# A change to a kernel

A Trainium2 kernel in Tile for eight cores. Each change is traced through the code before it is run; then its result is given, and at the end why.

## The inputs

From the reference program:

~~~python
kernel_name = 'mk_sandwich_d2_jaxref_r8_bdbc2e'
~~~

The reference program's inputs, by name, type and shape, before any split over the cores:

~~~text
L0_attn_hidden_states: bfloat16 [16, 256, 128]
L0_attn_Wq: bfloat16 [128, 128]
L0_attn_bq: bfloat16 [128]
L0_attn_Wk: bfloat16 [128, 128]
L0_attn_bk: bfloat16 [128]
L0_attn_Wv: bfloat16 [128, 128]
L0_attn_bv: bfloat16 [128]
L0_attn_Wo: bfloat16 [128, 128]
L0_attn_bo: bfloat16 [128]
L0_attn_ln_w: bfloat16 [128]
L0_attn_ln_b: bfloat16 [128]
L0_ffn_shared_w1: bfloat16 [512, 128]
L0_ffn_shared_w2: bfloat16 [128, 512]
L0_ffn_experts_w1: bfloat16 [8, 512, 128]
L0_ffn_experts_w2: bfloat16 [8, 128, 512]
L0_ffn_gate_w: bfloat16 [8, 128]
L1_attn_w_v: bfloat16 [128, 128]
L1_attn_b_v: bfloat16 [128]
L1_attn_w_wqk: bfloat16 [128, 256]
L1_attn_b_wqk: bfloat16 [256]
L1_attn_w_qk: bfloat16 [128, 256]
L1_attn_b_qk: bfloat16 [256]
L1_attn_w_out: bfloat16 [128, 128]
L1_attn_b_out: bfloat16 [128]
L1_attn_w_pos_embedding: bfloat16 [127]
L1_attn_pos_embedding: bfloat16 [511]
L1_ffn_Wr: bfloat16 [128, 16]
L1_ffn_Wg: bfloat16 [16, 128, 64]
L1_ffn_Wu: bfloat16 [16, 128, 64]
L1_ffn_Wd: bfloat16 [16, 64, 128]
L1_ffn_Sg: bfloat16 [128, 128]
L1_ffn_Su: bfloat16 [128, 128]
L1_ffn_Sd: bfloat16 [128, 128]
~~~

## The kernel

This version passes the check below.

~~~python
from itertools import zip_longest
import numpy as np
import concourse.bass as bass
import concourse.tile as tile
from concourse import mybir
F32 = mybir.dt.float32
BF = mybir.dt.bfloat16
ACT = mybir.ActivationFunctionType
OP = mybir.AluOpType
AX = mybir.AxisListType
PSUM = bass.MemoryType.PSUM
EPS = 1e-5
NB = 2
S = 256
D = 128
NH = 16
HD = 8
def input_shard_spec():
    eight = ("core_a", "core_b", "hbm")
    return {
        "L0_attn_hidden_states": (eight, None, None),
        "L0_ffn_experts_w1": (eight, None, None),
        "L0_ffn_experts_w2": (eight, None, None),
    }
def const_table():
    p = np.arange(128)
    bf = np.zeros((128, 384), np.float32)
    bf[p, p] = 1.0
    bf[0, 128:256] = 1.0
    bf[p, 256 + 127 - p] = 1.0
    words = (bf.view(np.uint32) >> 16).astype(np.uint16).view(np.float32)
    rest = np.zeros((128, 8), np.float32)
    rest[p, (p // HD) % 4] = 1.0
    rest[:, 4:6] = -0.5
    rest[:, 6] = EPS
    rest[:, 7] = EPS * EPS
    return np.concatenate([words, rest], axis=1)
class Net:
    def __init__(self, tc, ins, outs):
        self.tc, self.nc, self.outs = tc, tc.nc, outs
        self.starting, self.sides, self.rest, self.stT, self.loT = [], [], [None] * NB, [None] * NB, [None] * NB
        self.xT, self.G, self.CT, self.qk1 = [None] * NB, [None] * NB, [None] * NB, [None] * NB
        self.fill_from, self.xs, self.shift, self.fill = 3, [None] * NB, [None] * NB, []
        self.ins = {k: v[tuple(slice(None) for _ in v.shape)] for k, v in ins.items()}
    def load(self, cp):
        nc, ins = self.nc, self.ins
        t = lambda shape, dt, name: cp.tile(shape, dt, name=name)
        sync, act, gp = nc.sync, nc.scalar, nc.gpsimd
        self.x_bf = t([128, NB, 2, D], BF, "x_bf")
        xin = ins["L0_attn_hidden_states"]
        sync.dma_start(out=self.x_bf[:, 0], in_=xin[0].rearrange("(p i) d -> p i d", i=2))
        self.wqkv = t([128, 3, D], BF, "wqkv")
        self.cst = t([128, 200], F32, "cst")
        act.dma_start(out=self.cst[:], in_=nc.inline_tensor(const_table(), name="const_table")[:, :])
        self.lnwb = t([128, 2], BF, "lnwb")
        self.bqkv = t([128, 3 * D], BF, "bqkv")
        nc.vector.memset(self.bqkv[:], 0.0)
        sync.dma_start(out=self.lnwb[:, 0:1], in_=ins["L0_attn_ln_w"].unsqueeze(1))
        sync.dma_start(out=self.lnwb[:, 1:2], in_=ins["L0_attn_ln_b"].unsqueeze(1))
        for i, n in enumerate(("Wq", "Wk", "Wv")):
            sync.dma_start(out=self.wqkv[:, i], in_=ins["L0_attn_" + n][:, :])
        gp.dma_start(out=self.x_bf[:, 1], in_=xin[1].rearrange("(p i) d -> p i d", i=2))
        for i, n in enumerate(("bq", "bk", "bv")):
            sync.dma_start(out=self.bqkv[0:1, i * D:(i + 1) * D], in_=ins["L0_attn_" + n].unsqueeze(0))
        cb = self.cst[:].bitcast(BF)
        self.ident, self.row0, self.flip = cb[:, 0:128], cb[:, 128:256], cb[:, 256:384]
        self.maskf = self.cst[:, 192:196]
        self.nhalf = self.cst[:, 196:198]
        self.epsc = self.cst[:, 198:200]
        self.selm = t([128, 4, S], BF, "selm")
        gp.tensor_copy(self.selm[:], self.maskf.unsqueeze(2).broadcast_to([128, 4, S]))
        self.v1 = []
        for layer in range(2):
            row = []
            for b in range(NB):
                v = t([128, 2, NH, HD + 1], BF, f"v1_{layer}_{b}")
                gp.memset(v[:], 1.0)
                row.append(v)
            self.v1.append(row)
        self.vlh = [t([128, 2, NH, 2, HD + 1], BF, f"vlh{b}") for b in range(NB)]
        self.Cpad = [t([128, 2, 128], BF, f"Cpad{b}") for b in range(NB)]
        self.lnwbf = t([128, 2], F32, "lnwbf")
        nc.vector.tensor_copy(self.lnwbf[:], self.lnwb[:])
        self.bo = t([128, D], BF, "bo")
        sync.dma_start(out=self.bo[:], in_=ins["L0_attn_bo"].partition_broadcast(128))
        self.wo = t([128, D], BF, "wo")
        sync.dma_start(out=self.wo[:], in_=ins["L0_attn_Wo"][:, :])
        self.w1n = t([128, 2, 4, D], BF, "w1n")
        self.w2n = t([128, 2, 512], BF, "w2n")
        sync.dma_start(out=self.w1n[:, 0], in_=ins["L0_ffn_experts_w1"][0].rearrange("(p c) d -> p c d", c=4))
        sync.dma_start(out=self.w2n[:, 0], in_=ins["L0_ffn_experts_w2"][0])
        sync.dma_start(out=self.w1n[:, 1], in_=ins["L0_ffn_shared_w1"].rearrange("(p c) d -> p c d", c=4))
        sync.dma_start(out=self.w2n[:, 1], in_=ins["L0_ffn_shared_w2"][:, :])
        self.gw = t([128, D], BF, "gw")
        gp.memset(self.gw[:], 0.0)
        sync.dma_start(out=self.gw[0:8, :], in_=ins["L0_ffn_gate_w"][:, :])
        for b in range(NB):
            gp.memset(self.vlh[b][:], 0.0)
            gp.memset(self.Cpad[b][:], 0.0)
        self.selc = t([128, 8, 128], BF, "selc")
        gp.tensor_copy(self.selc[:].rearrange("p c (a f) -> p (c a) f", a=2), self.ident[:, 0:16].unsqueeze(2).broadcast_to([128, 16, 64]))
        self.wv1 = t([128, D], BF, "wv1")
        sync.dma_start(out=self.wv1[:], in_=ins["L1_attn_w_v"][:, :])
        self.wwqk = t([128, 2 * D], BF, "wwqk")
        sync.dma_start(out=self.wwqk[:], in_=ins["L1_attn_w_wqk"][:, :])
        self.wgqk = t([128, 2 * D], BF, "wgqk")
        sync.dma_start(out=self.wgqk[:], in_=ins["L1_attn_w_qk"][:, :])
        self.wout = t([128, D], BF, "wout")
        sync.dma_start(out=self.wout[:], in_=ins["L1_attn_w_out"][:, :])
        self.b1v = t([128, D], BF, "b1v")
        sync.dma_start(out=self.b1v[:], in_=ins["L1_attn_b_v"].partition_broadcast(128))
        self.b1o = t([128, D], BF, "b1o")
        sync.dma_start(out=self.b1o[:], in_=ins["L1_attn_b_out"].partition_broadcast(128))
        bq4 = t([128, 8], BF, "bq4")
        sync.dma_start(out=bq4[:, 0:2], in_=ins["L1_attn_b_wqk"].rearrange("(i p) -> p i", p=128))
        sync.dma_start(out=bq4[:, 2:4], in_=ins["L1_attn_b_qk"].rearrange("(i p) -> p i", p=128))
        sync.dma_start(out=bq4[:, 4:6], in_=ins["L1_attn_pos_embedding"][0:256].rearrange("(i p) -> p i", p=128))
        for h in range(2):
            sync.dma_start(out=bq4[h * 64:(h + 1) * 64, 6:7], in_=ins["L1_attn_w_pos_embedding"][0:64].unsqueeze(1))
        self.bq4r = bq4
        self.bq4 = t([128, 4], F32, "bq4f")
        self.posb = t([128, 3], F32, "posb")
        self.wr = t([128, 16], BF, "wr")
        sync.dma_start(out=self.wr[:], in_=ins["L1_ffn_Wr"][:, :])
        self.wg = t([128, 18, 64], BF, "wg")
        self.wu = t([128, 18, 64], BF, "wu")
        self.wd = t([128, 9, D], BF, "wd")
        for w, n, s in ((self.wg, "Wg", "Sg"), (self.wu, "Wu", "Su")):
            sync.dma_start(out=w[:, 16:18].rearrange("p a f -> p (a f)"), in_=ins["L1_ffn_" + s][:, :])
            sync.dma_start(out=w[:, 0:16], in_=ins["L1_ffn_" + n].rearrange("e d f -> d e f"))
        sync.dma_start(out=self.wd[:, 8], in_=ins["L1_ffn_Sd"][:, :])
        for h in range(2):
            sync.dma_start(out=self.wd[h * 64:(h + 1) * 64, 0:8],
                           in_=ins["L1_ffn_Wd"].rearrange("(c two) f d -> two f c d", two=2)[h])
        self.wt = [t([128, 2, 4, 128], BF, f"wt{e}") for e in range(2)]
        self.wall = t([128, 8, 2, 4, 128], BF, "wall")
        self.gwt = t([128, 8], BF, "gwt")
        self.rz = t([128, NB, 4, 32], F32, "rz")
        self.x1 = [t([128, 2, D], F32, f"xres{b}") for b in range(NB)]
    def prep_small(self):
        nc = self.nc
        ps = self.pp.tile([128, 128], BF, name="prep_ps", tag="ps1")
        nc.tensor.transpose(ps[:], self.gw[:], self.ident)
        nc.vector.tensor_copy(self.gwt[:], ps[:, 0:8])
        pf = self.pp.tile([128, 4], F32, name="flip_ps", tag="ps1")
        nc.tensor.matmul(pf[:, 0:3], self.flip, self.bq4r[:, 4:7], start=True, stop=True)
        nc.vector.tensor_copy(self.bq4[:], self.bq4r[:, 0:4])
        nc.vector.tensor_copy(self.posb[:, 0:1], pf[:, 1:2])
        nc.vector.tensor_copy(self.posb[:, 1:2], pf[:, 0:1])
        nc.vector.tensor_copy(self.posb[:, 2:3], pf[:, 2:3])
    def prep_w(self, e):
        nc = self.nc
        for half in range(2):
            ps = self.pp.tile([128, 4, 128], BF, name="prepw_ps", tag="ps1")
            for c in range(4):
                src = self.w2n[:, e].rearrange("p (q c) -> p c q", c=4)[:, c] if half else self.w1n[:, e, c]
                nc.tensor.transpose(ps[:, c], src, self.ident)
            nc.vector.tensor_copy(self.wt[e][:, half], ps[:])
    def prepare(self):
        yield 1.8
        self.prep_w(0)
        self.spread()
        yield 1.8
        self.prep_w(1)
        yield 1.8
        self.prep_small()
    def spread(self):
        with self.tc.collective(replica_groups=[list(range(8))], shared_outs=[self.wall[:]], sems=1) as cc:
            (recv,) = cc.sems
            flat = lambda a: a.rearrange("p a c q -> p (a c q)")
            cc.remote_dma_broadcast_einops(self.wall[:].rearrange("p r a c q -> p r (a c q)"), flat(self.wt[0][:]), remote_sem=recv, repeat="R p f -> S p R f")
            cc.wait_inc(recv, 16, acquire=[self.wall[:]])
    def weights(self, e, half):
        return self.wt[1][:, half] if e == 8 else self.wall[:, e, half]
    def stats(self, y, n, tag):
        nc, wp = self.nc, self.wp
        st = wp.tile([128, n, 6], F32, name="bnst", tag=tag + "st")
        mv = wp.tile([128, n, 2], F32, name="bnmv", tag=tag + "mv")
        for i in range(n):
            nc.vector.bn_stats(st[:, i], y[:, i])
        for i in range(n):
            nc.vector.bn_aggr(mv[:, i], st[:, i])
        return mv
    def rstd(self, mv, tag):
        nc, wp = self.nc, self.wp
        rs = wp.tile([128, 2], F32, name="rs", tag=tag + "rs")
        ve = wp.tile([128, 2], F32, name="ve", tag=tag + "ve")
        nc.vector.tensor_scalar(ve[:], mv[:, :, 1], EPS, None, OP.add)
        nc.gpsimd.tensor_tensor(rs[:], ve[:], self.nhalf, OP.pow)
        return rs
    def add_ln(self, b, y, x_in):
        nc, wp = self.nc, self.wp
        mv = self.stats(y, 2, "a")
        rs = self.rstd(mv, "a")
        for i in range(2):
            nc.vector.scalar_tensor_tensor(self.x1[b][:, i], y[:, i], rs[:, i:i + 1], x_in[:, i], OP.mult, OP.add)
        if self.shift[b] is None:
            self.shift[b] = wp.tile([128, 2], F32, name=f"shift{b}", bufs=1)
            nc.gpsimd.tensor_tensor(self.shift[b][:], mv[:, :, 0], rs[:], OP.mult)
        else:
            sh = wp.tile([128, 2], F32, name="sh", tag="sh")
            nc.gpsimd.tensor_tensor(sh[:], mv[:, :, 0], rs[:], OP.mult)
            nc.gpsimd.tensor_tensor(self.shift[b][:], self.shift[b][:], sh[:], OP.add)
    def ln(self, b):
        nc, wp = self.nc, self.wp
        mv = self.stats(self.x1[b], 2, "b")
        return mv, self.rstd(mv, "b")
    def attend(self, b, qT, kz, v1, bias=None, before=None, lag=3):
        nc = self.nc
        av = None
        todo = []
        state = {"first": True}
        def weigh(n):
            for kt, gp, jp, ex in todo[:n]:
                for gg in range(2):
                    for jj in range(2):
                        h = 4 * (2 * gp + gg) + 2 * jp + jj
                        for qt in range(2):
                            nc.tensor.matmul(av[:, qt, h], ex[:, gg, jj, qt * 128:(qt + 1) * 128], v1[:, kt, h],
                                             start=state["first"], stop=True, skip_group_check=True)
                            state["first"] = False
            del todo[:n]
        for c in range(8):
            kt, gp, jp = c // 4, c % 2, (c // 2) % 2
            sim = self.bp.tile([128, 2, 2, S], F32, name="sim", tag="big")
            for jj in range(2):
                for gg in range(2):
                    g, j = 2 * gp + gg, 2 * jp + jj
                    r = slice(32 * g, 32 * g + 32)
                    nc.tensor.matmul(sim[:, gg, jj], kz[r, j, kt * 128:(kt + 1) * 128], qT[r, :], start=True, stop=True)
            ex = self.wp.tile([128, 2, 2, S], BF, name="ex", tag="ex", bufs=6)
            nc.scalar.activation(ex[:], sim[:], ACT.Exp, bias=0.0 if bias is None else bias[:, kt:kt + 1])
            todo.append((kt, gp, jp, ex))
            if before is not None and c in before:
                before[c]()
            if c % 2 and c >= lag:
                if av is None:
                    av = self.pp.tile([128, 2, NH, HD + 1], F32, name="av", tag=f"ps{b}")
                weigh(2)
            yield 0.904
        self.rest[b] = lambda: (weigh(len(todo)), av)[1]
    def tick(self, dt):
        for side in self.sides:
            side[0] -= dt
        while self.sides:
            side = min(self.sides, key=lambda s: s[0])
            if side[0] > 0:
                break
            self.advance(side)
    def advance(self, side):
        with self.tc.high_priority(offset=400):
            dt = next(side[1], None)
        if dt is None:
            self.sides.remove(side)
        else:
            side[0] += dt
    def launch(self, gen):
        self.starting.append([0, gen])
    def run(self, main):
        for dt in main:
            self.tick(dt)
        for side in self.starting:
            self.sides.append(side)
            self.advance(side)
        self.starting = []
    def until(self, ready):
        while not ready():
            self.tick(max(0, min(s[0] for s in self.sides)))
    def normalise(self, av, rz, out):
        nc = self.nc
        nc.vector.reciprocal(rz, av[:, :, :, HD])
        nc.vector.tensor_tensor(out, av[:, :, :, 0:HD], rz.unsqueeze(3).broadcast_to([128, 2, NH, HD]), OP.mult)
    def transpose2(self, b, src, dst):
        nc = self.nc
        ps = self.pp.tile([128, 2, 128], BF, name="tp", tag=f"ps{b}")
        for i in range(2):
            nc.tensor.transpose(ps[:, i], src[:, i], self.ident)
        nc.vector.tensor_copy(dst, ps[:].rearrange("p i q -> p (i q)"))
    def start(self):
        nc, wp = self.nc, self.wp
        T = 4
        x = self.x_bf[:].rearrange("p b i d -> p (b i) d")
        st = wp.tile([128, T, 6], F32, name="st0", bufs=1)
        mv = wp.tile([128, T, 2], F32, name="mv0", bufs=1)
        rs = wp.tile([128, 2, T], F32, name="rs0", bufs=1)
        sd = wp.tile([128, 2, T], F32, name="sd0", bufs=1)
        dummy = wp.tile([128, 2], F32, name="dummy", bufs=1)
        nc.vector.memset(dummy[:], 0.0)
        nc.scalar.activation(dummy[:, 0:1], dummy[:, 1:2], ACT.Sqrt)
        self.L = wp.tile([128, T, D], F32, name="L", bufs=1)
        xi = wp.tile([128, T, D], BF, name="xi", bufs=1)
        self.qT0, self.kz0 = [None] * NB, [None] * NB
        def one(b):
            bs = slice(2 * b, 2 * b + 2)
            for i in (2 * b, 2 * b + 1):
                nc.vector.bn_stats(st[:, i], x[:, i])
                nc.vector.bn_aggr(mv[:, i], st[:, i])
            nc.scalar.activation(sd[:, 1, bs], mv[:, bs, 1], ACT.Sqrt, bias=self.epsc[:, 1:2], scale=1.0 + EPS)
            nc.scalar.activation(sd[:, 0, bs], mv[:, bs, 1], ACT.Sqrt, bias=self.epsc[:, 0:1])
            nc.vector.reciprocal(rs[:, 1, bs], sd[:, 1, bs])
            for i in (2 * b, 2 * b + 1):
                nc.vector.tensor_scalar(xi[:, i], x[:, i], mv[:, i, 0:1], rs[:, 1, i:i + 1], OP.subtract, OP.mult)
            yield
            xps = self.pp.tile([128, 2, 128], BF, name="xps", tag=f"ps{b}")
            for i in range(2):
                nc.tensor.transpose(xps[:, i], xi[:, 2 * b + i], self.ident)
            xT = wp.tile([128, S], BF, name="xT0")
            nc.vector.tensor_scalar(xT[:], xps[:].rearrange("p i q -> p (i q)"), self.lnwbf[:, 0:1], self.lnwbf[:, 1:2], OP.mult, OP.add)
            yield
            ss = wp.tile([128, 2, 32], F32, name="ss0")
            qk = wp.tile([128, 2, 2 * D], BF, name="qk0")
            qkv = self.bp.tile([128, 2, 512], F32, name="qkvps", tag="big")
            pss = [qkv[:, i, 0:3 * D] for i in range(2)]
            for i in range(2):
                nc.tensor.matmul(pss[i], self.row0, self.bqkv[:], start=True, stop=False)
            for i in range(2):
                nc.tensor.matmul(pss[i], xT[:, i * 128:(i + 1) * 128], self.wqkv[:].rearrange("p a d -> p (a d)"), start=False, stop=True)
            for i in range(2):
                sq = wp.tile([128, 2 * D], F32, name="sq0")
                nc.scalar.activation(sq[:], pss[i][:, 0:2 * D], ACT.Square)
                nc.vector.reduce_sum(ss[:, i], sq[:].rearrange("p (h d) -> p h d", d=HD), axis=AX.X)
            nrm = wp.tile([128, 2, 32], F32, name="nrm0")
            rn = wp.tile([128, 2, 32], F32, name="rn0")
            nc.scalar.activation(nrm[:], ss[:], ACT.Sqrt)
            nc.vector.reciprocal(rn[:], nrm[:])
            for i in range(2):
                nc.vector.scalar_tensor_tensor(qk[:, i].rearrange("p (h d) -> p h d", d=HD), rn[:, i].unsqueeze(2).broadcast_to([128, 32, HD]), 1e12,
                                               pss[i][:, 0:2 * D].rearrange("p (h d) -> p h d", d=HD), OP.min, OP.mult)
            for i in range(2):
                nc.scalar.copy(self.v1[0][b][:, i, :, 0:HD], pss[i][:, 2 * D:].rearrange("p (h d) -> p h d", d=HD))
            yield
            tps = self.pp.tile([128, 2, 2, 128], BF, name="qkT", tag=f"ps{b}")
            for a in range(2):
                for i in range(2):
                    nc.tensor.transpose(tps[:, a, i], qk[:, i, a * D:(a + 1) * D], self.ident)
            qT = wp.tile([128, S], BF, name=f"qT0_{b}", bufs=1)
            kz = wp.tile([128, 4, S], BF, name=f"kz0_{b}", bufs=1)
            nc.scalar.copy(qT[:], tps[:, 0].rearrange("p i q -> p (i q)"))
            kT = tps[:, 1].rearrange("p i q -> p (i q)")
            nc.vector.tensor_tensor(kz[:], kT.unsqueeze(1).broadcast_to([128, 4, S]), self.selm[:], OP.mult)
            self.qT0[b], self.kz0[b] = qT, kz
        for _ in zip_longest(*(one(b) for b in range(NB))):
            pass
        gp = nc.gpsimd
        nm = wp.tile([128, T], F32, name="nm0", bufs=1)
        self.Lh = wp.tile([128, T, D], BF, name="Lh", bufs=1)
        self.Ll = wp.tile([128, T, D], BF, name="Ll", bufs=1)
        nc.vector.reciprocal(rs[:, 0], sd[:, 0])
        gp.tensor_scalar(nm[:], mv[:, :, 0], -1.0, None, OP.mult)
        for i in range(T):
            gp.tensor_scalar(self.L[:, i], x[:, i], nm[:, i:i + 1], rs[:, 0, i:i + 1], OP.add, OP.mult)
            gp.tensor_tensor(self.L[:, i], self.L[:, i], self.bo[:], OP.add)
            gp.tensor_copy(self.Lh[:, i], self.L[:, i])
            gp.tensor_tensor(self.Ll[:, i], self.L[:, i], self.Lh[:, i], OP.subtract)
    def settle(self, b, stage, name):
        wp = self.wp
        yield 1.8
        av = self.rest[b]()
        st = wp.tile([128, 2, NH, HD], BF, name=f"state{name}", tag="state")
        self.normalise(av, self.rz[:, b, stage].rearrange("p (q h) -> p q h", q=2), st[:])
        yield 1.9
        sT = wp.tile([128, S], BF, name=f"stateT{name}", tag="stateT")
        self.transpose2(b, st[:].rearrange("p q h d -> p q (h d)"), sT[:])
        self.stT[b] = sT
        yield 0.7
    def l0_step(self, b, step):
        yield from self.attend(b, self.qT0[b], self.kz0[b], self.v1[0][b])
        self.launch(self.l0_after1(b) if step == 0 else self.l0_after2(b))
    def l0_after1(self, b):
        self.qT0[b] = None
        yield from self.settle(b, 0, "1")
        self.qT0[b] = self.stT[b]
    def l0_after2(self, b):
        nc = self.nc
        yield from self.settle(b, 1, "2")
        sT = self.stT[b]
        ops = self.pp.tile([128, 2, D], F32, name="ops", tag=f"ps{b}")
        for i in range(2):
            nc.tensor.matmul(ops[:, i], self.ident, self.Lh[:, 2 * b + i], start=True, stop=False)
            nc.tensor.matmul(ops[:, i], self.ident, self.Ll[:, 2 * b + i], start=False, stop=False)
            nc.tensor.matmul(ops[:, i], sT[:, i * 128:(i + 1) * 128], self.wo[:], start=False, stop=True)
        self.add_ln(b, ops, self.x_bf[:, b])
        yield from self.normed_T(b, True)
        self.l0_gate(b)
    def normed_T(self, b, split):
        nc, wp = self.nc, self.wp
        mv, rs = self.ln(b)
        hi = wp.tile([128, 2, D], BF, name="xhi", tag="xhi")
        xT = wp.tile([128, S], BF, name="xTn", tag="xTn")
        for i in range(2):
            nc.vector.tensor_scalar(hi[:, i], self.x1[b][:, i], mv[:, i, 0:1], rs[:, i:i + 1], OP.subtract, OP.mult)
        if split:
            nm = wp.tile([128, 2], F32, name="nmx", tag="nmx")
            xn = wp.tile([128, 2, D], F32, name="xn", tag="xn")
            nc.gpsimd.tensor_scalar(nm[:], mv[:, :, 0], -1.0, None, OP.mult)
            for i in range(2):
                nc.gpsimd.tensor_scalar(xn[:, i], self.x1[b][:, i], nm[:, i:i + 1], rs[:, i:i + 1], OP.add, OP.mult)
        yield 5.0 if split else 6.0
        ps = self.pp.tile([128, 2, 128], BF, name="xnps", tag=f"ps{b}")
        for i in range(2):
            nc.tensor.transpose(ps[:, i], hi[:, i], self.ident)
        if not split:
            nc.vector.tensor_copy(xT[:].rearrange("p (q i) -> p i q", i=2), ps[:])
            self.xT[b] = xT
            yield 0.7
            return
        nc.vector.tensor_copy(xT[:], ps[:].rearrange("p i q -> p (i q)"))
        self.xT[b] = xT
        lo = wp.tile([128, 2, D], BF, name="xlo", tag="xlo")
        loT = wp.tile([128, S], BF, name="xloT", tag="xloT")
        nc.vector.tensor_tensor(lo[:], xn[:], hi[:], OP.subtract)
        yield 0.9
        self.transpose2(b, lo, loT[:])
        self.loT[b] = loT
        yield 0.7
    def gate_logits(self, b, w, n):
        nc = self.nc
        ps = self.pp.tile([128, 2, n], F32, name="glps", tag=f"ps{b}")
        for i in range(2):
            for a, x in enumerate((self.xT[b], self.loT[b])):
                nc.tensor.matmul(ps[:, i], x[:, i * 128:(i + 1) * 128], w[:], start=(a == 0), stop=(a == 1))
        return ps
    def l0_gate(self, b):
        nc, wp = self.nc, self.wp
        lg = self.gate_logits(b, self.gwt, 8)
        m8 = wp.tile([128, 2, 8], F32, name="m8", tag="m8")
        mid = wp.tile([128, 2], F32, name="mid", tag="mid")
        th = wp.tile([128, 2, 8], F32, name="th8", tag="th8")
        G = wp.tile([128, 2, 8], F32, name="G", tag="G")
        for i in range(2):
            nc.vector.max(m8[:, i], lg[:, i])
        nc.vector.tensor_tensor(mid[:], m8[:, :, 0], m8[:, :, 1], OP.add)
        nc.vector.tensor_scalar(mid[:], mid[:], -0.5, None, OP.mult)
        for i in range(2):
            nc.scalar.activation(th[:, i], lg[:, i], ACT.Tanh, bias=mid[:, i:i + 1])
        nc.vector.tensor_scalar(th[:], th[:], 0.5, 0.5, OP.mult, OP.add)
        for i in range(2):
            nc.vector.scalar_tensor_tensor(G[:, i], lg[:, i], m8[:, i, 1:2], th[:, i], OP.is_ge, OP.mult)
        self.G[b] = G
    def l0_ffn(self, b):
        nc, wp = self.nc, self.wp
        xT = self.xT[b]
        acc = wp.tile([128, 2, D], F32, name="facc", tag="facc")
        todo = []
        def down(e, hs, yp):
            for i in range(2):
                for c in range(4):
                    nc.tensor.matmul(yp[:, i], hs[:, c, i * 128:(i + 1) * 128], self.weights(e, 1)[:, c], start=(c == 0), stop=(c == 3))
            if e == 8:
                nc.vector.tensor_copy(acc[:], yp[:])
            else:
                for i in range(2):
                    nc.vector.scalar_tensor_tensor(acc[:, i], yp[:, i], self.G[b][:, i, e:e + 1], acc[:, i], OP.mult, OP.add)
        for n, e in enumerate((8, 0, 1, 2, 3, 4, 5, 6, 7, None, None)):
            if e is not None:
                hp = self.fp.tile([128, 4, S], F32, name="hp", tag="hp")
                for c in range(4):
                    nc.tensor.matmul(hp[:, c], self.weights(e, 0)[:, c], xT[:], start=True, stop=True)
                hs = wp.tile([128, 4, S], BF, name="hs", tag="hs", bufs=4)
                nc.scalar.activation(hs[:], hp[:], ACT.Silu)
                todo.append((e, hs))
            if n > 1:
                yp = self.fp.tile([128, 2, D], F32, name="yp", tag="yp")
                if todo[0][0] != 8:
                    self.until(lambda: self.G[b] is not None)
                down(*todo.pop(0), yp)
            yield 1.07
        self.xT[b] = None
        self.launch(self.l1_pre(b, acc))
    def l1_pre(self, b, acc):
        nc, wp = self.nc, self.wp
        self.add_ln(b, acc, self.x1[b][:])
        yield from self.normed_T(b, False)
        xT = self.xT[b]
        v1, vlh = self.v1[1][b], self.vlh[b]
        qT, kz = [None, None], [None, None]
        for a, w in ((1, self.wwqk), (0, self.wgqk)):
            bi = 2 if a == 0 else 0
            pq = self.pp.tile([128, 2, S], F32, name="pq", tag=f"ps{b}")
            for c in (1, 0):
                nc.tensor.matmul(pq[:, c], w[:, c * D:(c + 1) * D], xT[:], start=True, stop=True)
            kb = wp.tile([128, S], BF, name="kb", tag=f"kb{a}")
            nc.vector.tensor_scalar(kb[:], pq[:, 1], self.bq4[:, bi + 1:bi + 2], None, OP.add)
            q = wp.tile([128, S], BF, name="q1", tag=f"q1{a}")
            nc.vector.tensor_scalar(q[:], pq[:, 0], self.bq4[:, bi:bi + 1], None, OP.add)
            k = wp.tile([128, 4, S], BF, name="k1", tag=f"k1{a}")
            nc.vector.tensor_tensor(k[:], kb[:].unsqueeze(1).broadcast_to([128, 4, S]), self.selm[:], OP.mult)
            qT[a], kz[a] = q, k
            if a == 1:
                yield 1.2
            if a == 1:
                vp = self.pp.tile([128, 2, D], F32, name="v1ps", tag=f"ps{b}")
                for i in range(2):
                    nc.tensor.matmul(vp[:, i], xT[:, i * 128:(i + 1) * 128], self.wv1[:], start=True, stop=True)
                for i in range(2):
                    nc.vector.tensor_tensor(v1[:, i, :, 0:HD], vp[:, i].rearrange("p (h d) -> p h d", d=HD),
                                            self.b1v[:].rearrange("p (h d) -> p h d", d=HD), OP.add)
                for hf in range(2):
                    hs = slice(hf * 64, (hf + 1) * 64)
                    nc.gpsimd.tensor_copy(vlh[hs, :, :, hf], v1[hs])
                yield 0.9
        self.qk1[b] = (qT, kz)
    def l1_attn(self, b):
        nc, wp = self.nc, self.wp
        qT, kz = self.qk1[b]
        v1, vlh = self.v1[1][b], self.vlh[b]
        exs = []
        for gp in range(2):
            sim = self.bp.tile([128, 2, 2, 4, 64], F32, name="wsim", tag="big")
            for i in range(2):
                for j in range(4):
                    for gg in range(2):
                        for hf in range(2):
                            r = slice(32 * (2 * gp + gg), 32 * (2 * gp + gg) + 32)
                            w0 = i * 128 + hf * 64
                            nc.tensor.matmul(sim[hf * 64:(hf + 1) * 64, gg, i, j], kz[1][r, j, w0:w0 + 64], qT[1][r, w0:w0 + 64],
                                             start=True, stop=True)
            ex = wp.tile([128, 2, 2, 4, 64], BF, name="wex", tag="wex")
            nc.scalar.activation(ex[:], sim[:], ACT.Exp, bias=self.posb[:, 2:3], scale=HD ** -0.5)
            exs.append(ex)
            yield 1.0
        wT = wp.tile([128, S], BF, name="wT", tag="wT")
        wst = wp.tile([128, 2, NH, HD], BF, name="wst", tag="wst")
        def weigh():
            wav = self.pp.tile([128, NH, 2, HD + 1], F32, name="wav", tag=f"ps{b}")
            for gp in range(2):
                for i in range(2):
                    for gg in range(2):
                        for j in range(4):
                            h = 4 * (2 * gp + gg) + j
                            nc.tensor.matmul(wav[64 * i:64 * i + 64, h], exs[gp][:, gg, i, j], vlh[:, i, h].rearrange("p a d -> p (a d)"),
                                             start=(gp + gg + j == 0), stop=True, skip_group_check=True)
            rzw = self.rz[:, b, 3].rearrange("p (f h) -> p h f", f=2)
            nc.vector.reciprocal(rzw, wav[:, :, :, HD])
            nc.vector.tensor_tensor(wst[:].rearrange("p f h d -> p h f d"), wav[:, :, :, 0:HD], rzw.unsqueeze(3).broadcast_to([128, NH, 2, HD]), OP.mult)
        def turn():
            wps = self.pp.tile([128, 2, 128], BF, name="wtp", tag=f"ps{b}")
            for f in range(2):
                nc.tensor.transpose(wps[:, f], wst[:, f].rearrange("p h d -> p (h d)"), self.ident)
            nc.vector.tensor_copy(wT[:].rearrange("p (i f q) -> p f i q", i=2, f=2), wps[:].rearrange("p f (i q) -> p f i q", i=2))
        yield from self.attend(b, qT[0], kz[0], v1, bias=self.posb, before={1: weigh, 4: turn}, lag=5)
        self.xT[b] = None
        self.launch(self.l1_after(b, wT))
    def l1_after(self, b, wT):
        nc, wp = self.nc, self.wp
        yield from self.settle(b, 2, "3")
        sT = self.stT[b]
        ops = self.pp.tile([128, 2, D], F32, name="ops1", tag=f"ps{b}")
        for i in range(2):
            nc.tensor.matmul(ops[:, i], self.row0, self.b1o[:], start=True, stop=False)
            for a, z in enumerate((wT, sT)):
                nc.tensor.matmul(ops[:, i], z[:].rearrange("p (q i) -> p i q", i=2)[:, i], self.wout[:], start=False, stop=(a == 1))
        self.add_ln(b, ops, self.x1[b][:])
        yield from self.normed_T(b, True)
        yield from self.l1_gate(b)
    def l1_gate(self, b):
        nc, wp = self.nc, self.wp
        lg = self.gate_logits(b, self.wr, 16)
        m8 = wp.tile([128, 2, 8], F32, name="m8b", tag="m8")
        nm = wp.tile([128, 2], F32, name="nm", tag="nm")
        th = wp.tile([128, 2, 16], F32, name="th16", tag="th16")
        zs = wp.tile([128, 2], F32, name="zs", tag="zs")
        mk = wp.tile([128, 2, 16], F32, name="mk", tag="mk")
        C = self.Cpad[b]
        for i in range(2):
            nc.vector.max(m8[:, i], lg[:, i])
        nc.vector.tensor_scalar(nm[:], m8[:, :, 0], -0.5, None, OP.mult)
        for i in range(2):
            nc.scalar.activation(th[:, i], lg[:, i], ACT.Tanh, bias=nm[:, i:i + 1], scale=0.5)
        for i in range(2):
            nc.vector.tensor_scalar(mk[:, i], lg[:, i], m8[:, i, 1:2], None, OP.is_ge)
        nc.vector.tensor_scalar(th[:], th[:], -0.5, 0.5, OP.mult, OP.add)
        nc.vector.reciprocal(th[:], th[:])
        nc.vector.tensor_scalar(th[:], th[:], -1.0, None, OP.add)
        nc.vector.reduce_sum(zs[:], th[:], axis=AX.X)
        nc.vector.tensor_tensor(mk[:], mk[:], th[:], OP.mult)
        nc.vector.reciprocal(zs[:], zs[:])
        nc.vector.tensor_tensor(C[:, :, 0:16], mk[:], zs[:].unsqueeze(2).broadcast_to([128, 2, 16]), OP.mult)
        yield 3.0
        CT = wp.tile([128, S], BF, name="CT", tag="CT")
        self.transpose2(b, C, CT[:])
        self.CT[b] = CT
    def l1_ffn(self, b, mine):
        nc, wp = self.nc, self.wp
        xT = self.xT[b]
        p = wp.tile([128, 9, S], BF, name="p1", tag="p1")
        h = wp.tile([128, 8, S], BF, name="h1", tag="h1")
        for (c0, c1) in ((8, 9), (0, 2), (2, 4), (4, 6), (6, 8)):
            n = c1 - c0
            gu = self.bp.tile([128, 2, 2, S], F32, name="gu", tag="big")
            for a, w in enumerate((self.wg, self.wu)):
                for c in range(c0, c1):
                    nc.tensor.matmul(gu[:, a, c - c0], w[:, 2 * c:2 * c + 2].rearrange("p a f -> p (a f)"), xT[:], start=True, stop=True)
            sg = wp.tile([128, 2, S], BF, name="sg", tag="sg", bufs=3)
            nc.scalar.activation(sg[:, 0:n], gu[:, 0, 0:n], ACT.Silu)
            nc.vector.tensor_tensor(p[:, c0:c1], gu[:, 1, 0:n], sg[:, 0:n], OP.mult)
            yield 0.6
        self.until(lambda: self.CT[b] is not None)
        CT = self.CT[b]
        cb = [self.bp.tile([128, 4, S], F32, name="cb", tag="big") for _ in range(2)]
        cs = wp.tile([128, 4, S], BF, name="cs", tag="cs")
        yp = self.bp.tile([128, 2, 512], F32, name="yp1", tag="big")
        def down(c, src):
            for i in range(2):
                nc.tensor.matmul(yp[:, i, 0:D], src[:, i * 128:(i + 1) * 128], self.wd[:, c], start=(c == 8), stop=(c == 7))
        for q, c in ((0, 0), (1, 0), (0, 2), (1, 2)):
            for d in range(c, c + 2):
                nc.tensor.matmul(cb[q][:, d], self.selc[:, 4 * q + d], CT[:], start=True, stop=True)
            if q:
                nc.scalar.copy(cs[:, c:c + 2], cb[q][:, c:c + 2])
        down(8, p[:, 8])
        for q, c in ((0, 0), (0, 2), (1, 0), (1, 2)):
            nc.vector.tensor_tensor(h[:, 4 * q + c:4 * q + c + 2], (cs if q else cb[0])[:, c:c + 2], p[:, 4 * q + c:4 * q + c + 2], OP.mult)
        for c in range(8):
            down(c, h[:, c])
        yp = yp[:, :, 0:D]
        mv = self.stats(yp, 2, "a")
        rs = self.rstd(mv, "a")
        yield 0.5
        t = wp.tile([128, 2, D], F32, name="lnt2", tag="lnt")
        sh = wp.tile([128, 2], F32, name="sh2", tag="sh")
        nc.gpsimd.tensor_tensor(sh[:], mv[:, :, 0], rs[:], OP.mult)
        nc.gpsimd.tensor_tensor(sh[:], self.shift[b][:], sh[:], OP.add)
        for i in range(2):
            nc.vector.scalar_tensor_tensor(t[:, i], yp[:, i], rs[:, i:i + 1], self.x1[b][:, i], OP.mult, OP.add)
        for i in range(2):
            nc.vector.tensor_scalar(mine[:, i], t[:, i], sh[:, i:i + 1], None, OP.subtract)
def kernel(tc, ins, outs):
    nc = tc.nc
    out = outs[0]
    net = Net(tc, ins, outs)
    with tc.sbuf_pool(name="const", bufs=1) as cp:
        net.load(cp)
        mine = cp.tile([128, NB, 2, D], BF, name="mine")
        every = [cp.tile([128, 8, 2 * D], BF, name=f"every{b}") for b in range(NB)]
        with tc.sbuf_pool(name="work", bufs=2) as wp, tc.psum_pool(name="ps", bufs=1) as pp:
            net.wp, net.pp = wp, pp
            order = tc.manual_schedule(engines={mybir.EngineType.PE})
            with tc.psum_pool(name="big", bufs=3) as bp:
                net.bp = bp
                order.__enter__()
                net.start()
                net.sides.append([0, net.prepare()])
                for step in range(2):
                    for b in range(NB):
                        net.until(lambda: net.qT0[b] is not None)
                        net.run(net.l0_step(b, step))
            with tc.psum_pool(name="ffn", bufs=2, reuse_waits="tile") as fp:
                net.fp = fp
                for b in range(NB):
                    net.until(lambda: net.xT[b] is not None)
                    net.run(net.l0_ffn(b))
            with tc.psum_pool(name="big1", bufs=3, reuse_waits="tile") as bp:
                net.bp = bp
                for b in range(NB):
                    net.until(lambda: net.qk1[b] is not None)
                    net.run(net.l1_attn(b))
                for b in range(NB):
                    net.until(lambda: net.xT[b] is not None)
                    net.run(net.l1_ffn(b, mine[:, b]))
                    with tc.collective(replica_groups=[list(range(8))], shared_outs=[every[b][:]], sems=1) as cc:
                        (recv,) = cc.sems
                        cc.remote_dma_broadcast_einops(every[b][:], mine[:, b].rearrange("p i d -> p (i d)"), remote_sem=recv, repeat="R p f -> S p R f")
                        cc.wait_inc(recv, 16, acquire=[every[b][:]])
                    nc.sync.dma_start(out=out[:, :, :].rearrange("(r b) (p i) d -> b p r (i d)", b=NB, i=2)[b], in_=every[b][:])
                order.__exit__(None, None, None)
~~~

## The check

Each version is built for the chip and then run in the instruction-level simulator with its race detector on. The run must end, and the outputs must be finite and agree with the reference within bounds. A version can fail by a data race, a semaphore race, a deadlock, NaN or inf, wrong values, a read of memory that it has not written, or a refusal by the build. The simulator fills memory that was never written with NaN and refuses most reads of bytes that still belong to an earlier tile. Tile gives a tile its slot at its first write; tiles of one tag take their slots in the order in which the code first writes them, while other ready work may be reordered; a deadlock over slots is found when the kernel is built.

## Change 1, to the kernel above

~~~diff
--- before.py
+++ after.py
@@ -40,7 +40,7 @@
         self.tc, self.nc, self.outs = tc, tc.nc, outs
         self.starting, self.sides, self.rest, self.stT, self.loT = [], [], [None] * NB, [None] * NB, [None] * NB
         self.xT, self.G, self.CT, self.qk1 = [None] * NB, [None] * NB, [None] * NB, [None] * NB
-        self.fill_from, self.xs, self.shift, self.fill = 3, [None] * NB, [None] * NB, []
+        self.weighed, self.shift = 0, [None] * NB
         self.ins = {k: v[tuple(slice(None) for _ in v.shape)] for k, v in ins.items()}
     def load(self, cp):
         nc, ins = self.nc, self.ins
@@ -135,6 +135,8 @@
         self.wt = [t([128, 2, 4, 128], BF, f"wt{e}") for e in range(2)]
         self.wall = t([128, 8, 2, 4, 128], BF, "wall")
         self.gwt = t([128, 8], BF, "gwt")
+        self.ones = t([128, 128], BF, "ones")
+        gp.memset(self.ones[:], 1.0)
         self.rz = t([128, NB, 4, 32], F32, "rz")
         self.x1 = [t([128, 2, D], F32, f"xres{b}") for b in range(NB)]
     def prep_small(self):
@@ -289,7 +291,7 @@
         nc.scalar.activation(dummy[:, 0:1], dummy[:, 1:2], ACT.Sqrt)
         self.L = wp.tile([128, T, D], F32, name="L", bufs=1)
         xi = wp.tile([128, T, D], BF, name="xi", bufs=1)
-        self.qT0, self.kz0 = [None] * NB, [None] * NB
+        self.qT0, self.kz0, self.q0 = [None] * NB, [None] * NB, [None] * NB
         def one(b):
             bs = slice(2 * b, 2 * b + 2)
             for i in (2 * b, 2 * b + 1):
@@ -339,6 +341,7 @@
             kT = tps[:, 1].rearrange("p i q -> p (i q)")
             nc.vector.tensor_tensor(kz[:], kT.unsqueeze(1).broadcast_to([128, 4, S]), self.selm[:], OP.mult)
             self.qT0[b], self.kz0[b] = qT, kz
+            self.q0[b] = qT
         for _ in zip_longest(*(one(b) for b in range(NB))):
             pass
         gp = nc.gpsimd
@@ -544,6 +547,7 @@
     def l1_after(self, b, wT):
         nc, wp = self.nc, self.wp
         yield from self.settle(b, 2, "3")
+        self.weighed += 1
         sT = self.stT[b]
         ops = self.pp.tile([128, 2, D], F32, name="ops1", tag=f"ps{b}")
         for i in range(2):
@@ -553,6 +557,112 @@
         self.add_ln(b, ops, self.x1[b][:])
         yield from self.normed_T(b, True)
         yield from self.l1_gate(b)
+    def check_sums(self, flag):
+        gp, wp = self.nc.gpsimd, self.wp
+        rz = self.rz[:].rearrange("p b s n -> p (b s n)")
+        n = NB * 4 * 32
+        lo = wp.tile([128, n], F32, name="in_lo", bufs=1)
+        hi = wp.tile([128, n], F32, name="in_hi", bufs=1)
+        gp.tensor_scalar(lo[:], rz, 1e-26, None, OP.is_gt)
+        gp.tensor_scalar(hi[:], rz, 1e26, None, OP.is_lt)
+        gp.tensor_tensor(lo[:], lo[:], hi[:], OP.mult)
+        while n > 1:
+            n //= 2
+            gp.tensor_tensor(lo[:, 0:n], lo[:, 0:n], lo[:, n:2 * n], OP.mult)
+        gp.tensor_copy(flag, lo[:, 0:1].broadcast_to([128, 2]))
+    def count(self, flags):
+        nc, wp = self.nc, self.wp
+        ps = self.pp.tile([128, 8], F32, name="good_ps", tag="ps0")
+        nc.tensor.matmul(ps[0:1, :], self.ones[:, 0:1], flags, start=True, stop=True)
+        least = wp.tile([1, 1], mybir.dt.int32, name="least", bufs=1)
+        nc.vector.tensor_reduce(least[:], ps[0:1, :], axis=AX.X, op=OP.min)
+        return least
+    def key_rows(self):
+        nc, wp = self.nc, self.wp
+        ps = self.sp.tile([128, 4, S], F32, name="rows_ps", tag="sim")
+        dg = wp.tile([128, 3, 128], BF, name="dg", bufs=1)
+        for a in range(3):
+            nc.vector.tensor_scalar(dg[:, a], self.ident, self.posb[:, a:a + 1], None, OP.mult)
+            nc.tensor.matmul(ps[:, a, 0:128], self.ones[:], dg[:, a], start=True, stop=True)
+        self.grow = wp.tile([128, 1, S], F32, name="grow", bufs=1)
+        self.wrow = wp.tile([128, 2, S], F32, name="wrow", bufs=1)
+        for a in range(2):
+            nc.vector.tensor_copy(self.grow[:, 0, a * 128:(a + 1) * 128], ps[:, a, 0:128])
+        nc.vector.memset(self.wrow[:], -1e30)
+        for qt in range(2):
+            for hf in range(2):
+                w = 2 * qt + hf
+                nc.vector.tensor_copy(self.wrow[64 * hf:64 * hf + 64, qt, 64 * w:64 * w + 64], ps[64 * hf:64 * hf + 64, 2, 0:64])
+    def attend_max(self, b, qT, kz, v1, bias=None, scale=1.0):
+        nc, wp = self.nc, self.wp
+        av = self.pp.tile([128, 2, NH, HD + 1], F32, name="avm", tag=f"ps{b}")
+        for qt in range(2):
+            for g in range(4):
+                r = slice(32 * g, 32 * g + 32)
+                sim = self.sp.tile([128, 4, S], F32, name="simm", tag="sim")
+                for j in range(4):
+                    nc.tensor.matmul(sim[:, j], qT[r, qt * 128:(qt + 1) * 128], kz[r, j, :], start=True, stop=True)
+                z = wp.tile([128, 4, S], F32, name="zm", tag="zm")
+                if bias is None:
+                    nc.vector.tensor_copy(z[:], sim[:])
+                else:
+                    row = bias[:, min(qt, bias.shape[1] - 1)]
+                    nc.vector.scalar_tensor_tensor(z[:], sim[:], scale, row.unsqueeze(1).broadcast_to([128, 4, S]), OP.mult, OP.add)
+                nm = wp.tile([128, 4], F32, name="nmm", tag="nmm")
+                nc.vector.reduce_max(nm[:], z[:], axis=AX.X)
+                nc.vector.tensor_scalar(nm[:], nm[:], -1.0, None, OP.mult)
+                ex = wp.tile([128, 4, S], BF, name="exm", tag="exm")
+                for j in range(4):
+                    nc.scalar.activation(ex[:, j], z[:, j], ACT.Exp, bias=nm[:, j:j + 1])
+                pt = self.sp.tile([128, 4, 2, 128], BF, name="exps", tag="ext")
+                for j in range(4):
+                    for kt in range(2):
+                        nc.tensor.transpose(pt[:, j, kt], ex[:, j, kt * 128:(kt + 1) * 128], self.ident)
+                exT = wp.tile([128, 4, 2, 128], BF, name="exTm", tag="exTm")
+                nc.vector.tensor_copy(exT[:], pt[:])
+                for j in range(4):
+                    for kt in range(2):
+                        nc.tensor.matmul(av[:, qt, 4 * g + j], exT[:, j, kt], v1[:, kt, 4 * g + j], start=(kt == 0), stop=(kt == 1),
+                                         skip_group_check=True)
+        return av
+    def window_max(self, b):
+        wp = self.wp
+        qT, kz = self.qk1[b]
+        av = self.attend_max(b, qT[1], kz[1], self.v1[1][b], self.wrow, HD ** -0.5)
+        wst = wp.tile([128, 2, NH, HD], BF, name="wstm", tag="wstm")
+        self.normalise(av, self.rz[:, b, 3].rearrange("p (q h) -> p q h", q=2), wst[:])
+        wT = wp.tile([128, S], BF, name="wTm", tag="wTm")
+        self.transpose2(b, wst[:].rearrange("p q h d -> p q (h d)"), wT[:])
+        return wT
+    def again(self, mine):
+        tc = self.tc
+        self.xT, self.G, self.CT, self.qk1 = [None] * NB, [None] * NB, [None] * NB, [None] * NB
+        self.shift = [None] * NB
+        drain = lambda: self.until(lambda: not self.sides)
+        with tc.psum_pool(name="safe0", bufs=2) as self.sp:
+            self.key_rows()
+            for b in range(NB):
+                for after, qT in ((self.l0_after1, self.q0[b]), (self.l0_after2, None)):
+                    av = self.attend_max(b, qT or self.stT[b], self.kz0[b], self.v1[0][b])
+                    self.rest[b] = lambda av=av: av
+                    for _ in after(b):
+                        pass
+        with tc.psum_pool(name="safef", bufs=2) as self.fp:
+            for b in range(NB):
+                self.run(self.l0_ffn(b))
+            drain()
+        with tc.psum_pool(name="safe1", bufs=2) as self.sp:
+            for b in range(NB):
+                wT = self.window_max(b)
+                qT, kz = self.qk1[b]
+                av = self.attend_max(b, qT[0], kz[0], self.v1[1][b], self.grow)
+                self.rest[b] = lambda av=av: av
+                for _ in self.l1_after(b, wT):
+                    pass
+        with tc.psum_pool(name="safeg", bufs=3) as self.bp:
+            for b in range(NB):
+                self.run(self.l1_ffn(b, mine[b]))
+            drain()
     def l1_gate(self, b):
         nc, wp = self.nc, self.wp
         lg = self.gate_logits(b, self.wr, 16)
@@ -631,8 +741,16 @@
     net = Net(tc, ins, outs)
     with tc.sbuf_pool(name="const", bufs=1) as cp:
         net.load(cp)
-        mine = cp.tile([128, NB, 2, D], BF, name="mine")
-        every = [cp.tile([128, 8, 2 * D], BF, name=f"every{b}") for b in range(NB)]
+        width = [2 * D + 2, 2 * D]
+        packed = [cp.tile([128, width[b]], BF, name=f"mine{b}") for b in range(NB)]
+        mine = [packed[b][:, 0:2 * D].rearrange("p (i d) -> p i d", i=2) for b in range(NB)]
+        every = [cp.tile([128, 8, width[b]], BF, name=f"every{b}") for b in range(NB)]
+        def send(b):
+            with tc.collective(replica_groups=[list(range(8))], shared_outs=[every[b][:]], sems=1) as cc:
+                (recv,) = cc.sems
+                cc.remote_dma_broadcast_einops(every[b][:], packed[b][:], remote_sem=recv, repeat="R p f -> S p R f")
+                cc.wait_inc(recv, 16, acquire=[every[b][:]])
+            nc.sync.dma_start(out=out[:, :, :].rearrange("(r b) (p i) d -> b p r (i d)", b=NB, i=2)[b], in_=every[b][:, :, 0:2 * D])
         with tc.sbuf_pool(name="work", bufs=2) as wp, tc.psum_pool(name="ps", bufs=1) as pp:
             net.wp, net.pp = wp, pp
             order = tc.manual_schedule(engines={mybir.EngineType.PE})
@@ -657,10 +775,15 @@
                     net.run(net.l1_attn(b))
                 for b in range(NB):
                     net.until(lambda: net.xT[b] is not None)
-                    net.run(net.l1_ffn(b, mine[:, b]))
-                    with tc.collective(replica_groups=[list(range(8))], shared_outs=[every[b][:]], sems=1) as cc:
-                        (recv,) = cc.sems
-                        cc.remote_dma_broadcast_einops(every[b][:], mine[:, b].rearrange("p i d -> p (i d)"), remote_sem=recv, repeat="R p f -> S p R f")
-                        cc.wait_inc(recv, 16, acquire=[every[b][:]])
-                    nc.sync.dma_start(out=out[:, :, :].rearrange("(r b) (p i) d -> b p r (i d)", b=NB, i=2)[b], in_=every[b][:])
+                    net.run(net.l1_ffn(b, mine[b]))
+                    if b == 0:
+                        net.until(lambda: net.weighed == NB)
+                        net.check_sums(packed[0][:, 2 * D:2 * D + 2])
+                    send(b)
+                least = net.count(every[0][:, :, 2 * D])
                 order.__exit__(None, None, None)
+            worst = nc.values_load(least[0:1, 0:1], min_val=0, max_val=128)
+            with tc.If(worst < 128):
+                net.again(mine)
+                for b in range(NB):
+                    send(b)
~~~

### Trace

1. Hunks in the diff's order.
- `__init__`: drops `fill_from`, `xs`, `fill`; adds `weighed = 0`.
- `load`: adds `ones` [128,128] BF, set by a Pool memset.
- `start`: `q0[b]` keeps each `qT` tile.
- `l1_after`: `self.weighed += 1` after `settle`.
- New methods: `check_sums`, `count`, `key_rows`, `attend_max`, `window_max`, `again`; new tags `in_lo`, `in_hi`, `least`, `dg`, `grow`, `wrow`, `zm`, `nmm`, `exm`, `exTm`, `wstm`, `wTm`; PSUM tags `sim`, `ext`, and `ps0` for `count`.
- `kernel`: `mine` becomes `packed` of widths 258 and 256; `every` follows; `send(b)` holds the collective and the store; the check, count, register load and `tc.If` come after.

2. Names. Are removed fields still read? No remaining line uses `self.fill`, `self.fill_from` or `self.xs`. `self.shift` is kept. `ones` is written by memset before `count` and `key_rows` read it.

3. `packed`. `mine[0]` is columns 0:256 seen as [128,2,128], and `l1_ffn` writes `mine[:, i]` for i=0 and i=1, which covers all 256. The flag fills 256:258 through `gp.tensor_copy(flag, ...)`. All 258 columns are therefore written before `send(0)` broadcasts `packed[0][:]`. `packed[1]` has 256 columns, all from `l1_ffn(1)`. The receive shape is [128,8,258] for b=0, with a rank pitch of 516 bytes. The store takes `every[b][:, :, 0:2 * D]`, shape [128,8,256], against `b p r (i d)` of [128,8,256]. The shapes agree.

4. `check_sums` order. Could `rz` be read before it is written? Its 256 columns are b(2) × stage(4) × 32. `settle` writes stages 0, 1, 2 for each b through `normalise`; `rzw` writes stage 3 through [128,16,2]. `weighed` reaches 2 only when both `l1_after` generators have passed `settle(b, 2, "3")`, so the last write, stage 2 of b=1, precedes `check_sums` in program order. Stage 3 was written in `weigh()` inside `l1_attn`. Every column has a writer, and Tile's dependencies order the Vector writes before the Pool reads.

5. Could `until(lambda: net.weighed == NB)` take `min` of an empty list? `run(l1_attn(1))` appends `l1_after(1)` to `sides`. It is removed only on exhaustion, long after the increment. At weighed=1 a side is present.

6. Pool arithmetic. The first trip has n=128: `lo[:, 0:128] *= lo[:, 128:256]`; a middle trip has n=16; the last has n=1. Output and first input coincide exactly, the other half is disjoint, and no partition is crossed. Eight trips leave the product in column 0. All operands are SBUF, which Pool may use. L0 first-step keys and queries have unit norm per head, so sums lie near 256 times a factor between 1/e and e, well inside 1e-26 to 1e26. The other stages pass without a running maximum, so they are finite; a drawn float32 input that reaches sums beyond 1e26 is improbable. The flag is 1.0, exact in BF.

7. `count`. `self.ones[:, 0:1]` is [128,1], and `every[0][:, :, 256]` is [128,8] with a step of 258 elements. The result is 1 row × 8 columns, each 128 with good flags. `ps0` is one bank; its earlier tile, the `CT` transpose of b=0 or a predecessor, was read before. The Vector reduce reads one PSUM row and writes an int32 [1,1] to SBUF. Is a narrowing rule hit? Output is 4 bytes, the operation is a minimum, nothing is summed, and 128 converts exactly. The accumulation of 128 ones is fp32 in PSUM. The builder's exact test on an int32 reduce output is not printed.

8. Visibility of `every[0]` to the matmul: `cc.wait_inc(recv, 16, acquire=[every[b][:]])` gives the write that the matmul depends on. Does PE order make a cycle? `count` is the last PE item in the manual order, after `l1_ffn(1)`; the collective needs `packed[0]` only, whose producers are earlier. No cycle follows.

9. The branch. `worst` is loaded after `least`, and lies in 0..128. Do cores agree? Each core reduces the same eight received flag columns, one per rank, so all compute the same minimum; one core cannot enter a collective alone. With 128 everywhere, `worst < 128` is false.

10. The branch must still build. PSUM: `ps0` and `ps1` are two banks; `big1` is closed, since `worst` sits outside it. `safe0`/`safe1`: `sim` is 4×256×4 = 4096 B, two banks, ×2 = 4; `ext` is 4×2×128×2 = 2048 B, ×2 = 2; total 8 with `ps`. `safef`: `hp` 2×2 plus `yp` 1×2 = 6, total 8. `safeg`: 3×2 = 6, total 8. Each fits the 8 banks stated in the Trainium skill's PSUM page.

11. SBUF growth is about 24 KiB: `zm` 8, `exm` 4, `exTm` 4, `wrow` 2, checks 2, `grow` 1, the rest 3. Constants are near 59 KiB and earlier work tiles near 95 KiB, so the total is about 180 KiB, against about 208 usable. It fits.

12. Slots inside the branch. Could `bufs=1` tiles block? `Lh`, `Ll`, `kz0_b`, `qT0_b` are never reallocated. `shift0` is, but the old tile's last reader is `l1_ffn(0)`. `xTn` has two slots: b=0 and b=1 from `l0_after2`, then `l1_pre(0)` takes the slot that `l0_ffn(0)` has finished with, and `l1_pre(1)` likewise. In `safe1`, `l1_after(0)` reuses `l1_pre(0)`'s slot, already read. `stateT` is consumed: `stT[b]` of step 1 is used before step 2's is written. `av` on `ps{b}` is read in `settle` before the transpose takes the bank. No cycle.

13. Operand legality. `attend_max` matmuls take both operands at r = 32g; N=256 fp32 is 1 KiB within a bank. `av` groups are kt=0 with start, then kt=1; each closes before the next start clears the bank's bits, so sums survive in written order. `zm` reads one PSUM input with an SBUF row. `wrow` copies keep partitions 64hf on both sides.

14. The second `send` writes peers' `every[b]` while a slower core may still be storing it. `shared_outs=[every[b][:]]` declares the buffer to the collective, which has ready signals that peers wait for. The branch is not entered with these inputs anyway.

15. Weighing. The executed additions are the flag, the wider broadcast, the count and the register load; each has a writer and an ordering edge. The riskiest new access is the matmul read of `every[0][:, :, 2 * D]`, closed by `acquire=[every[b][:]]` and by `gp.tensor_copy(flag, ...)`. The residual risk is a builder refusal over the collective inside `tc.If` or the int32 reduce. The forecast is a pass.

Verdict before the run: it passes the check (chance of passing: 73 in 100).

### Result

The version passed the check.

## Why change 1 passed

A near version read memory that it had not written, or went out of bounds:

~~~text
concourse.bass_interp.WorkerFailure: Worker process crashed during simulation: 1 (exit code 1), 2 (exit code 1), 3 (exit code 1), 4 (exit code 1), 5 (exit code 1), 6 (exit code 1), 7 (exit code 1), 8 (exit code 1)
Worker 1 raised RuntimeError: Attempt to read data for sbuf tensor rz_187 (id: 45) accessed memory that's partially uninitialized
(The other workers' errors are in this exception's `raised`, and on stderr.)
~~~

From that version to this one:

~~~diff
--- before.py
+++ after.py
@@ -41,5 +41,5 @@
         self.starting, self.sides, self.rest, self.stT, self.loT = [], [], [None] * NB, [None] * NB, [None] * NB
         self.xT, self.G, self.CT, self.qk1 = [None] * NB, [None] * NB, [None] * NB, [None] * NB
-        self.fill_from, self.xs, self.shift, self.fill = 3, [None] * NB, [None] * NB, []
+        self.weighed, self.shift = 0, [None] * NB
         self.ins = {k: v[tuple(slice(None) for _ in v.shape)] for k, v in ins.items()}
     def load(self, cp):
@@ -548,4 +548,5 @@
         nc, wp = self.nc, self.wp
         yield from self.settle(b, 2, "3")
+        self.weighed += 1
         sT = self.stT[b]
         ops = self.pp.tile([128, 2, D], F32, name="ops1", tag=f"ps{b}")
@@ -569,5 +570,5 @@
             n //= 2
             gp.tensor_tensor(lo[:, 0:n], lo[:, 0:n], lo[:, n:2 * n], OP.mult)
-        gp.tensor_copy(flag, lo[:, 0:1])
+        gp.tensor_copy(flag, lo[:, 0:1].broadcast_to([128, 2]))
     def count(self, flags):
         nc, wp = self.nc, self.wp
@@ -775,7 +776,8 @@
                 for b in range(NB):
                     net.until(lambda: net.xT[b] is not None)
+                    net.run(net.l1_ffn(b, mine[b]))
                     if b == 0:
-                        net.check_sums(packed[0][:, 2 * D:2 * D + 1])
-                    net.run(net.l1_ffn(b, mine[b]))
+                        net.until(lambda: net.weighed == NB)
+                        net.check_sums(packed[0][:, 2 * D:2 * D + 2])
                     send(b)
                 least = net.count(every[0][:, :, 2 * D])
~~~

The easiest place to break was the read of the whole `rz` tile in `check_sums`: 256 columns, 2 batches × 4 stages × 32. The stage-2 columns of batch 1 are written only when the side generator `l1_after(1)` reaches `self.normalise(av, self.rz[:, b, stage]...)` inside `settle(b, 2, "3")`. That generator is launched at the end of `l1_attn(1)` and its first advance stops at `yield 1.8`, so nothing is written yet.

The near version called `check_sums` before `l1_ffn(0)`, having waited only for `net.xT[b]` of b=0. The message names `rz_187` as "partially uninitialized" and gives no columns. The yields settle them: `l1_after(0)` sets `xT[0]` after 1.8 + 1.9 + 0.7 + 5.0 = 9.4, and `l1_attn(1)` ticks 2×1.0 + 8×0.904 = 9.232, so the wait for `xT[0]` adds at most 0.168 while `l1_after(1)` still has 1.8 to go. Batch 1's 32 stage-2 columns are then the only ones with no write traced. In this version `net.until(lambda: net.weighed == NB)` does not return until both generators have passed `settle` and reached `self.weighed += 1` (by the yields, `l1_ffn(0)`, now run first, has already taken them there), so every write precedes the Pool read in the traced program. The deciding rule comes from the code and the message: Tile orders a read after writes already traced, and a write traced later cannot fill an earlier read.

The near diff also widens the flag from one column to two, without which column 257 of `packed[0]` would be broadcast unwritten; the message does not concern that.

On a chip. No chip run of this version is shown, and a pass in the simulator leaves that open.

The trace in hindsight. The forecast was right. Step 4 decided it: stage 2 of batch 1 is the last write and the `weighed` wait puts it first; step 5 closes the empty list.
Step 13 holds: `av` lies in one bank, 2×16×9×4 = 1152 bytes, and each group's `kt=1` matmul comes before the next group's start.
Step 11's "about 180 KiB" is the sum of 24, 59 and 95, of which only the 24 is broken down by tile; the pass settles that it fits. Step 12's "No cycle" and step 7's reduce doubt are settled for the build by the pass. Step 14 leans on "ready signals" and on the branch being skipped; the result does not print `worst`, so it does not show whether the arm ran.

To carry over. When a new check reads a whole tile filled piecewise by interleaved generators, list each slice's writer and find the line that forces the last generator past its write before the read is traced.
